# Bilinear field-pair interactions on gathered embeddings, feeding a three-layer dense head

A Trainium2 kernel in raw Bass, and a series of changes to it. Each change is traced through the code, then its result is given.

The batch of 1024 is handled in two halves of 512; for each half, 256 blocks in 64 quads multiply transposed embedding couples by pairwise kernels. GpSimd gathers embedding rows into `gathered`, PE transposes each couple into `couple_ps`, and ScalarE and VectorE, with GpSimd for some quads of `k_lo`, split the couples (`split`) and the kernel blocks (`k_hi`, `k_lo`) into a high and a low part for the F32R matmuls. VectorE multiplies each duo in `bil` by the partner embeddings into `prod`, and PE reduces the products with `sel_sb` into `z_ps`, which ScalarE copies to `z_sb`. SP streams `k_raw` chunks and places the dense rows in `z_sb`, and PE and ScalarE run the head layers. Rings of slots hold the intermediates, and counting semaphores order all engines.

## The inputs

The reference program's inputs, by name, type and shape:

~~~text
dense_ctx: float32 [1024, 16]
ids: int32 [1024, 32]
tbl_0: float32 [125000, 64]
tbl_1: float32 [125000, 64]
tbl_2: float32 [12500, 64]
tbl_3: float32 [1250, 64]
tbl_4: float32 [1000, 64]
tbl_5: float32 [1000, 64]
tbl_6: float32 [12500, 64]
tbl_7: float32 [1000, 64]
tbl_8: float32 [1250, 64]
tbl_9: float32 [1250, 64]
tbl_10: float32 [125000, 64]
tbl_11: float32 [12500, 64]
tbl_12: float32 [1250, 64]
tbl_13: float32 [1000, 64]
tbl_14: float32 [12500, 64]
tbl_15: float32 [1250, 64]
tbl_16: float32 [1250, 64]
tbl_17: float32 [1250, 64]
tbl_18: float32 [1000, 64]
tbl_19: float32 [1250, 64]
tbl_20: float32 [1250, 64]
tbl_21: float32 [1250, 64]
tbl_22: float32 [1250, 64]
tbl_23: float32 [1000, 64]
tbl_24: float32 [1000, 64]
tbl_25: float32 [1000, 64]
tbl_26: float32 [1250, 64]
tbl_27: float32 [12500, 64]
tbl_28: float32 [12500, 64]
tbl_29: float32 [1250, 64]
tbl_30: float32 [12500, 64]
tbl_31: float32 [1250, 64]
W_top1: float32 [512, 512]
b_top1: float32 [512]
W_top2: float32 [512, 256]
b_top2: float32 [256]
W_top3: float32 [256, 1]
L0_rec_kernel: float32 [64, 496, 64]
~~~

## The kernel

This version passes the check below.

~~~python
from contextlib import ExitStack
import numpy as np
import concourse.bass as bass
from concourse import mybir
F32 = mybir.dt.float32
F32R = mybir.dt.float32r
I32 = mybir.dt.int32
ALU = mybir.AluOpType
ACT = mybir.ActivationFunctionType
P = 128
BATCH, FIELDS, EMBED, DENSE = 1024, 32, 64, 16
HIDDEN1, HIDDEN2 = 512, 256
HALVES = 2
HB = BATCH // HALVES
SUBS = HB // P
TILES = BATCH // P
COUPLES = FIELDS // 2
BLOCKS = [(j, m) for j in range(1, FIELDS) for m in range((j + 1) // 2)]
NBLK = len(BLOCKS)
QUAD = 4
QUADS = NBLK // QUAD
DUOS = NBLK // 2
GROUP_QUADS = P // (2 * QUAD)
GROUPS = QUADS // GROUP_QUADS
CHUNK_QUADS = 4
CHUNKS = QUADS // CHUNK_QUADS
MT1, MT2 = HIDDEN1 // P, HIDDEN2 // P
K_RING, S_RING, E_RING, G_RING, Y_RING = 3, 6, 3, 8, 4
HI_AHEAD, LO_AHEAD = 3, 2
def pair_index(i, j):
    return i * (2 * FIELDS - i - 1) // 2 + j - i - 1
def z_row(q, s):
    g, r = divmod(q, GROUP_QUADS * QUAD)
    return g, 32 * (r % QUAD) + 2 * (r // QUAD) + s
LONE = [q for q, (j, m) in enumerate(BLOCKS) if 2 * m + 1 == j]
FIRST_BLOCK = [next(q for q, (j, _) in enumerate(BLOCKS) if j // 2 == m) for m in range(COUPLES)]
END_BLOCK = FIRST_BLOCK[1:] + [NBLK]
def couple_quad(h, m):
    need = h * QUADS + FIRST_BLOCK[m] // QUAD
    ahead = 0 if h == 0 and m < 6 else 2
    return max(need - ahead, 0)
COUPLES_AT = [[] for _ in range(HALVES * QUADS)]
for _h in range(HALVES):
    for _m in range(COUPLES):
        COUPLES_AT[couple_quad(_h, _m)].append((_h, _m))
def lo_by_pool(q):
    h, n = divmod(q, QUADS)
    return n >= 26 and n % 2 == 0 if h == 0 else n >= 24
def lo_count(q, pool):
    return sum(lo_by_pool(n) == pool for n in range(q + 1))
def gather_quad(n):
    return couple_quad(*divmod(n - G_RING, COUPLES)) + 1 if n >= G_RING else 0
GATHERS_AT = [[n for n in range(HALVES * COUPLES) if gather_quad(n) == q] for q in range(HALVES * QUADS)]
HEAD_AT = {QUADS + 3 + n: ("l1", n) for n in range(MT1)}
HEAD_AT |= {QUADS + 3 + MT1 + 2 + n: ("l2", n) for n in range(MT2)}
HEAD_AT[QUADS + 3 + MT1 + 2 + MT2 + 2] = ("l3", 0)
HEAD_STEPS = MT1 + MT2 + 1
def interaction_tower(nc, ids, tables, dense_rows, k_blocks, w1, b1, w2, b2, w3, ident, selector, y):
    ctx = ExitStack()
    with ctx:
        def sb(name, shape, dt=F32):
            return ctx.enter_context(nc.sbuf_tensor(name, shape, dt))
        def pb(name, shape):
            return ctx.enter_context(nc.psum_tensor(name, shape, F32))
        def sem(name):
            return ctx.enter_context(nc.semaphore(name))
        ids_sb = sb("ids_sb", [P, TILES, FIELDS], I32)
        ident_sb = sb("ident_sb", [P, P])
        sel_sb = sb("sel_sb", [P, GROUP_QUADS, 32])
        b1_sb = sb("b1_sb", [P, MT1])
        b2_sb = sb("b2_sb", [P, MT2])
        w1_sb = sb("w1_sb", [P, GROUPS, HIDDEN1])
        w2_sb = sb("w2_sb", [P, MT1, HIDDEN2])
        w3_sb = sb("w3_sb", [P, MT2])
        gathered = sb("gathered", [P, G_RING, SUBS, P])
        k_raw = sb("k_raw", [P, K_RING, CHUNK_QUADS, QUAD * P])
        k_hi = sb("k_hi", [P, S_RING, QUAD * P], F32R)
        k_lo = sb("k_lo", [P, S_RING, QUAD * P], F32R)
        emb = sb("emb", [P, HALVES, COUPLES, HB])
        split = sb("split", [P, E_RING, 2, HB], F32R)
        prod = sb("prod", [P, Y_RING, 2 * HB])
        z_sb = sb("z_sb", [P, GROUPS, HB])
        h1_sb = sb("h1_sb", [P, MT1, HB])
        h2_sb = sb("h2_sb", [P, MT2, HB])
        y_sb = sb("y_sb", [P, TILES])
        bil = [pb(f"bil{i}", [P, 2 * HB]) for i in range(2)]
        z_ps = [pb(f"z_ps{i}", [P, HB]) for i in range(2)]
        couple_ps = pb("couple_ps", [P, HB])
        head_ps = pb("head_ps", [P, HB])
        ids_loaded = sem("ids_loaded")
        consts_loaded = sem("consts_loaded")
        head_loaded = sem("head_loaded")
        couple_gathered = [sem(f"couple_gathered{i}") for i in range(G_RING)]
        k_loaded = [sem(f"k_loaded{i}") for i in range(K_RING)]
        couple_transposed = sem("couple_transposed")
        emb_kept = sem("emb_kept")
        emb_lo = sem("emb_lo")
        k_hi_ready = sem("k_hi_ready")
        k_lo_by_dve = sem("k_lo_by_dve")
        k_lo_by_pool = sem("k_lo_by_pool")
        block_done = sem("block_done")
        duo_multiplied = sem("duo_multiplied")
        quad_reduced = sem("quad_reduced")
        z_copied = sem("z_copied")
        dense_placed = [sem(f"dense_placed{g}") for g in range(GROUPS)]
        head_done = sem("head_done")
        head_kept = sem("head_kept")
        y_stored = sem("y_stored")
        def rows_placed(h, g):
            return 16 * (h + 1) * sum(z_row(q, 1)[0] == g for q in LONE)
        def wait_lo(engine, q):
            if lo_by_pool(q):
                engine.wait_ge(k_lo_by_pool, lo_count(q, True))
            else:
                engine.wait_ge(k_lo_by_dve, lo_count(q, False))
        block = ctx.enter_context(nc.Block())
        @block.sync
        def _(sp):
            sp.dma_start(ids_sb[:, :, :], ids.rearrange("(p t) f -> p t f", p=P)).then_inc(ids_loaded, 16)
            def load_chunk(n):
                if n >= K_RING:
                    last = (n - K_RING + 1) * CHUNK_QUADS - 1
                    sp.wait_ge(k_hi_ready, last + 1)
                    sp.wait_ge(k_lo_by_dve, lo_count(last, False))
                    if lo_count(last, True):
                        sp.wait_ge(k_lo_by_pool, lo_count(last, True))
                c = n % CHUNKS
                src = k_blocks[:, c * CHUNK_QUADS * QUAD * P:(c + 1) * CHUNK_QUADS * QUAD * P]
                for d in range(2):
                    dst = k_raw[d * EMBED:(d + 1) * EMBED, n % K_RING, :, :].rearrange("p q n -> p (q n)")
                    sp.dma_start(dst, src).then_inc(k_loaded[n % K_RING], 16)
            def place_dense(group):
                h, g = divmod(group, GROUPS)
                sp.wait_ge(z_copied, group + 1)
                for f, q in enumerate(LONE):
                    zg, row = z_row(q, 1)
                    if zg == g:
                        sp.dma_start(z_sb[row:row + 1, g, :], dense_rows[f:f + 1, h * HB:(h + 1) * HB])\
                          .then_inc(dense_placed[g], 16)
            load_chunk(0)
            sp.dma_start(ident_sb[:, :], ident).then_inc(consts_loaded, 16)
            sp.dma_start(sel_sb[:, :, :], selector.rearrange("p (k c) -> p k c", c=32)).then_inc(consts_loaded, 16)
            load_chunk(1)
            load_chunk(2)
            sp.dma_start(w1_sb[:, :, :], w1.rearrange("(g p) n -> p g n", p=P)).then_inc(head_loaded, 16)
            sp.dma_start(w2_sb[:, :, :], w2.rearrange("(g p) n -> p g n", p=P)).then_inc(head_loaded, 16)
            sp.dma_start(w3_sb[:, :], w3).then_inc(head_loaded, 16)
            sp.dma_start(b1_sb[:, :], b1).then_inc(head_loaded, 16)
            sp.dma_start(b2_sb[:, :], b2).then_inc(head_loaded, 16)
            for n in range(K_RING, HALVES * CHUNKS):
                group, left = divmod(n - 3, GROUP_QUADS // CHUNK_QUADS)
                if left == 0 and group >= 1:
                    place_dense(group - 1)
                load_chunk(n)
            place_dense(HALVES * GROUPS - 1)
            sp.wait_ge(head_kept, HALVES * HEAD_STEPS)
            sp.dma_start(y.rearrange("(p t) o -> p (t o)", p=P), y_sb[:, :]).then_inc(y_stored, 16)
            sp.wait_ge(y_stored, 16)
        @block.gpsimd
        def _(pool):
            def gather_couple(n):
                h, m = divmod(n, COUPLES)
                if n >= G_RING:
                    pool.wait_ge(couple_transposed, n - G_RING + 1)
                for s in range(2):
                    for t in range(SUBS):
                        f = 2 * m + s
                        pool.indirect_dma_start(
                            gathered[:, n % G_RING, t, s * EMBED:(s + 1) * EMBED], None, tables[f],
                            bass.IndirectOffsetOnAxis(ap=ids_sb[:, h * SUBS + t, f:f + 1], axis=0),
                        ).then_inc(couple_gathered[n % G_RING], 16)
            def split_lo(q):
                chunk = q // CHUNK_QUADS
                pool.wait_ge(k_hi_ready, q + 1)
                pool.tensor_tensor(k_lo[:, q % S_RING, :], k_raw[:, chunk % K_RING, q % CHUNK_QUADS, :],
                                   k_hi[:, q % S_RING, :].bitcast(F32), ALU.subtract).then_inc(k_lo_by_pool, 1)
            pool.wait_ge(ids_loaded, 16)
            for q in range(HALVES * QUADS):
                for n in GATHERS_AT[q]:
                    gather_couple(n)
                if q + LO_AHEAD < HALVES * QUADS and lo_by_pool(q + LO_AHEAD):
                    split_lo(q + LO_AHEAD)
        @block.scalar
        def _(act):
            def split_hi(q):
                chunk = q // CHUNK_QUADS
                act.wait_ge(k_loaded[chunk % K_RING], 32 * (chunk // K_RING + 1))
                if q >= S_RING:
                    act.wait_ge(block_done, QUAD * (q - S_RING + 1))
                act.activation(k_hi[:, q % S_RING, :], k_raw[:, chunk % K_RING, q % CHUNK_QUADS, :], ACT.Copy)\
                   .then_inc(k_hi_ready, 1)
            def keep_couple(h, m):
                n = h * COUPLES + m
                act.wait_ge(couple_transposed, n + 1)
                if n >= E_RING:
                    ph, pm = divmod(n - E_RING, COUPLES)
                    act.wait_ge(block_done, ph * NBLK + END_BLOCK[pm])
                act.activation(emb[:, h, m, :], couple_ps[:, :], ACT.Copy)
                if m > 0:
                    act.activation(split[0:EMBED, n % E_RING, 0, :], couple_ps[0:EMBED, :], ACT.Copy)
                act.activation(split[EMBED:P, n % E_RING, 1, :], couple_ps[EMBED:P, :], ACT.Copy).then_inc(emb_kept, 1)
            def copy_z(group):
                act.wait_ge(quad_reduced, (group + 1) * GROUP_QUADS)
                if group >= GROUPS:
                    act.wait_ge(head_done, (group // GROUPS - 1) * HEAD_STEPS + MT1)
                act.activation(z_sb[:, group % GROUPS, :], z_ps[group % 2][:, :], ACT.Copy).then_inc(z_copied, 1)
            def keep_head(h, kind, n, bank):
                step = {"l1": n, "l2": MT1 + n, "l3": MT1 + MT2}[kind]
                act.wait_ge(head_done, h * HEAD_STEPS + step + 1)
                if kind == "l1":
                    act.activation(h1_sb[:, n, :], bank, ACT.Relu, bias=b1_sb[:, n:n + 1]).then_inc(head_kept, 1)
                elif kind == "l2":
                    act.activation(h2_sb[:, n, :], bank, ACT.Relu, bias=b2_sb[:, n:n + 1]).then_inc(head_kept, 1)
                else:
                    act.activation(y_sb[:, h * SUBS:(h + 1) * SUBS], bank[:, 0:SUBS], ACT.Copy).then_inc(head_kept, 1)
            act.wait_ge(head_loaded, 16 * 5)
            for q in range(HI_AHEAD):
                split_hi(q)
            for q in range(HALVES * QUADS):
                for h, m in COUPLES_AT[q]:
                    keep_couple(h, m)
                if q + HI_AHEAD < HALVES * QUADS:
                    split_hi(q + HI_AHEAD)
                if q and q % GROUP_QUADS == 0:
                    copy_z(q // GROUP_QUADS - 1)
                if q in HEAD_AT:
                    keep_head(0, *HEAD_AT[q], head_ps[:, :])
            copy_z(HALVES * GROUPS - 1)
            for n in range(MT1):
                keep_head(HALVES - 1, "l1", n, bil[n // 2][:, n % 2 * HB:(n % 2 + 1) * HB])
            for n in range(MT2):
                keep_head(HALVES - 1, "l2", n, z_ps[n][:, :])
            keep_head(HALVES - 1, "l3", 0, head_ps[:, :])
        @block.vector
        def _(dve):
            def split_lo(q):
                chunk = q // CHUNK_QUADS
                dve.wait_ge(k_hi_ready, q + 1)
                dve.tensor_tensor(k_lo[:, q % S_RING, :], k_raw[:, chunk % K_RING, q % CHUNK_QUADS, :],
                                  k_hi[:, q % S_RING, :].bitcast(F32), ALU.subtract).then_inc(k_lo_by_dve, 1)
            def split_couple(h, m):
                n = h * COUPLES + m
                dve.wait_ge(emb_kept, n + 1)
                if m > 0:
                    dve.tensor_tensor(split[EMBED:P, n % E_RING, 0, :], emb[0:EMBED, h, m, :],
                                      split[0:EMBED, n % E_RING, 0, :].bitcast(F32), ALU.subtract)
                dve.tensor_tensor(split[0:EMBED, n % E_RING, 1, :], emb[EMBED:P, h, m, :],
                                  split[EMBED:P, n % E_RING, 1, :].bitcast(F32), ALU.subtract).then_inc(emb_lo, 1)
            def multiply(d):
                h, first = divmod(2 * d, NBLK)
                ma, mb = BLOCKS[first][1], BLOCKS[first + 1][1]
                dve.wait_ge(block_done, 2 * d + 2)
                if d >= Y_RING:
                    dve.wait_ge(quad_reduced, (d - Y_RING) // 2 + 1)
                dve.wait_ge(emb_kept, h * COUPLES + max(BLOCKS[first][0], BLOCKS[first + 1][0]) // 2 + 1)
                out = prod[:, d % Y_RING, :]
                if mb > ma:
                    dve.tensor_tensor(out.rearrange("p (b n) -> p b n", b=2),
                                      bil[d % 2][:, :].rearrange("p (b n) -> p b n", b=2),
                                      emb[:, h, ma:mb + 1:mb - ma, :], ALU.mult).then_inc(duo_multiplied, 1)
                else:
                    dve.tensor_tensor(out[:, 0:HB], bil[d % 2][:, 0:HB], emb[:, h, ma, :], ALU.mult)
                    dve.tensor_tensor(out[:, HB:2 * HB], bil[d % 2][:, HB:2 * HB], emb[:, h, mb, :], ALU.mult)\
                       .then_inc(duo_multiplied, 1)
            for q in range(LO_AHEAD):
                split_lo(q)
            for q in range(HALVES * QUADS):
                for h, m in COUPLES_AT[q]:
                    split_couple(h, m)
                multiply(2 * q)
                if q + LO_AHEAD < HALVES * QUADS and not lo_by_pool(q + LO_AHEAD):
                    split_lo(q + LO_AHEAD)
                multiply(2 * q + 1)
        @block.tensor
        def _(pe):
            def transpose_couple(h, m):
                n = h * COUPLES + m
                pe.wait_ge(couple_gathered[n % G_RING], 16 * 2 * SUBS * (n // G_RING + 1))
                if n:
                    pe.wait_ge(emb_kept, n)
                for t in range(SUBS):
                    last = pe.transpose(couple_ps[:, t * P:(t + 1) * P], gathered[:, n % G_RING, t, :], ident_sb[:, :])
                last.then_inc(couple_transposed, 1)
            def bilinear(b):
                h, q = divmod(b, NBLK)
                j, _ = BLOCKS[q]
                n = h * COUPLES + j // 2
                quad, at = divmod(b, QUAD)
                if at == 0:
                    wait_lo(pe, quad)
                if q == 0 or BLOCKS[q - 1][0] // 2 != j // 2:
                    pe.wait_ge(emb_lo, n + 1)
                if b % 2 == 0 and b >= 4:
                    pe.wait_ge(duo_multiplied, b // 2 - 1)
                out = bil[b // 2 % 2][:, b % 2 * HB:(b % 2 + 1) * HB]
                moving = split[:, n % E_RING, j % 2, :]
                cols = slice(at * P, (at + 1) * P)
                pe.matmul(out, k_hi[:, quad % S_RING, cols], moving, start=True, stop=False)
                pe.matmul(out, k_lo[:, quad % S_RING, cols], moving, start=False, stop=True).then_inc(block_done, 1)
            def reduce_quad(q):
                group, k = divmod(q, GROUP_QUADS)
                pe.wait_ge(duo_multiplied, 2 * q + 2)
                if k == 0 and group >= 2:
                    pe.wait_ge(z_copied, group - 1)
                for c in range(QUAD):
                    d = 2 * q + c // 2
                    last = pe.matmul(z_ps[group % 2][32 * c:32 * (c + 1), :], sel_sb[:, k, :],
                                     prod[:, d % Y_RING, c % 2 * HB:(c % 2 + 1) * HB],
                                     start=k == 0, stop=k == GROUP_QUADS - 1, tile_position=(0, 32 * c))
                last.then_inc(quad_reduced, 1)
            def head(h, kind, n, bank):
                before = h * HEAD_STEPS
                if kind == "l1":
                    if h == 0:
                        pe.wait_ge(head_kept, before + n)
                    for g in range(GROUPS):
                        pe.wait_ge(z_copied, h * GROUPS + g + 1)
                        pe.wait_ge(dense_placed[g], rows_placed(h, g))
                        last = pe.matmul(bank, w1_sb[:, g, n * P:(n + 1) * P], z_sb[:, g, :],
                                         start=g == 0, stop=g == GROUPS - 1)
                elif kind == "l2":
                    pe.wait_ge(head_kept, before + MT1 + (n if h == 0 else 0))
                    for g in range(MT1):
                        last = pe.matmul(bank, w2_sb[:, g, n * P:(n + 1) * P], h1_sb[:, g, :],
                                         start=g == 0, stop=g == MT1 - 1)
                else:
                    pe.wait_ge(head_kept, before + MT1 + MT2)
                    for t in range(SUBS):
                        for g in range(MT2):
                            last = pe.matmul(bank[:, t:t + 1], h2_sb[:, g, t * P:(t + 1) * P], w3_sb[:, g:g + 1],
                                             start=g == 0, stop=g == MT2 - 1)
                last.then_inc(head_done, 1)
            pe.wait_ge(consts_loaded, 32)
            for q in range(HALVES * QUADS):
                for h, m in COUPLES_AT[q]:
                    transpose_couple(h, m)
                for b in range(QUAD * q, QUAD * (q + 1)):
                    bilinear(b)
                if q:
                    reduce_quad(q - 1)
                if q in HEAD_AT:
                    head(0, *HEAD_AT[q], head_ps[:, :])
            reduce_quad(HALVES * QUADS - 1)
            pe.wait_ge(duo_multiplied, HALVES * DUOS)
            for n in range(MT1):
                head(HALVES - 1, "l1", n, bil[n // 2][:, n % 2 * HB:(n % 2 + 1) * HB])
            for n in range(MT2):
                head(HALVES - 1, "l2", n, z_ps[n][:, :])
            head(HALVES - 1, "l3", 0, head_ps[:, :])
def kernel(**inputs):
    import concourse.bacc as bacc
    from concourse.bass_utils import run_bass_kernel_spmd
    get = {k: np.asarray(v) for k, v in inputs.items()}
    k = get["L0_rec_kernel"]
    k_blocks = np.zeros((EMBED, NBLK, 2, EMBED), k.dtype)
    for q, (j, m) in enumerate(BLOCKS):
        for s in range(2):
            if 2 * m + s < j:
                k_blocks[:, q, s] = k[:, pair_index(2 * m + s, j)]
    order = np.zeros((GROUPS, P), np.int64)
    for q, (j, m) in enumerate(BLOCKS):
        for s in range(2):
            i = 2 * m + s
            order[z_row(q, s)] = pair_index(i, j) if i < j else FIELDS * (FIELDS - 1) // 2 + LONE.index(q)
    selector = np.zeros((P, GROUP_QUADS, 32), np.float32)
    for n in range(GROUP_QUADS):
        for s in range(2):
            selector[s * EMBED:(s + 1) * EMBED, n, 2 * n + s] = 1.0
    dense = get["dense_ctx"].reshape(P, TILES, DENSE).transpose(2, 1, 0).reshape(DENSE, BATCH)
    arrays = {
        "ids": get["ids"],
        "dense_rows": dense,
        "k_blocks": k_blocks.reshape(EMBED, -1),
        "w1": get["W_top1"][order.ravel()],
        "b1": get["b_top1"].reshape(MT1, P).T,
        "w2": get["W_top2"],
        "b2": get["b_top2"].reshape(MT2, P).T,
        "w3": get["W_top3"].reshape(MT2, P).T,
        "ident": np.eye(P, dtype=np.float32),
        "selector": selector.reshape(P, -1),
    }
    arrays |= {f"tbl_{f}": get[f"tbl_{f}"] for f in range(FIELDS)}
    arrays = {f"in_{name}": np.ascontiguousarray(a) for name, a in arrays.items()}
    nc = bacc.Bacc("TRN2", target_bir_lowering=False, num_devices=1)
    aps = {name[3:]: nc.dram_tensor(name, a.shape, mybir.dt.from_np(a.dtype), kind="ExternalInput").ap()
           for name, a in arrays.items()}
    y = nc.dram_tensor("out_y", (BATCH, 1), F32, kind="ExternalOutput").ap()
    tables = [aps.pop(f"tbl_{f}") for f in range(FIELDS)]
    interaction_tower(nc, tables=tables, y=y, **aps)
    r = run_bass_kernel_spmd(nc, [arrays], core_ids=[0])
    return r.results[0]["out_y"]
~~~

## The check

Each version is built for the chip and then run in the instruction-level simulator with its race detector on. The run must end, and the outputs must be finite and agree with the reference within bounds. A version can fail by a data race (a PSUM bank conflict among them), a semaphore race, a deadlock, NaN or inf, wrong values, a read of memory that it has not written, or a refusal by the build. The simulator fills memory that was never written with NaN and refuses most reads of bytes that still belong to an earlier tile.

## Change 1, to the kernel above

~~~diff
--- before.py
+++ after.py
@@ -214,13 +214,13 @@
                 else:
                     act.activation(y_sb[:, h * SUBS:(h + 1) * SUBS], bank[:, 0:SUBS], ACT.Copy).then_inc(head_kept, 1)
             act.wait_ge(head_loaded, 16 * 5)
-            for q in range(HI_AHEAD):
-                split_hi(q)
+            split_hi(0)
+            split_hi(1)
             for q in range(HALVES * QUADS):
                 for h, m in COUPLES_AT[q]:
                     keep_couple(h, m)
-                if q + HI_AHEAD < HALVES * QUADS:
-                    split_hi(q + HI_AHEAD)
+                if q + 2 < HALVES * QUADS:
+                    split_hi(q + 2)
                 if q and q % GROUP_QUADS == 0:
                     copy_z(q // GROUP_QUADS - 1)
                 if q in HEAD_AT:
~~~

The scalar engine now runs `split_hi` two quads ahead of its main loop instead of three, with the priming calls and the loop offset both changed. Two things are to be checked: whether each `split_lo`, on either engine, can get its `k_hi_ready` count without a circular wait, and whether `keep_couple`'s `block_done` wait at the turn of the halves needs only quads whose `split_hi` was issued earlier.

ScalarE issues `split_hi(0)` and `split_hi(1)` ahead of the loop, and `split_hi(q + 2)` in pass q after that pass's `keep_couple` calls. VectorE's priming calls need `k_hi_ready` at 1 and 2. In pass q, VectorE or GpSimd runs `split_lo(q + 2)`, which needs q + 3, the number of splits ScalarE has issued by then. `split_hi(q + 2)` waits for 4(q − 3) blocks, the end of quad q − 4. VectorE's preceding `multiply(2 * q)` needs only quad q, whose `k_lo` came in pass q − 2. Every wait therefore leads to earlier work.

At the turn, `keep_couple(1, 2)` runs in pass 63 with n = 18 and needs 256 blocks, while quads 0 to 62 give 252. The other four are quad 63, and `split_hi(63)` was issued in pass 61. Its `bilinear(254)` needs `duo_multiplied` at 126, from VectorE's pass 62, where `split_lo(64)` needs `split_hi(64)` of ScalarE's pass 62. `keep_couple(1, 3)` in pass 64 needs 257, one block of quad 64. Every other couple needs no more than the blocks before its pass.

Verdict: it passes the check.

Result: the version passed the check.

## Change 2, on top of change 1

~~~diff
--- before.py
+++ after.py
@@ -43,14 +43,6 @@
 for _h in range(HALVES):
     for _m in range(COUPLES):
         COUPLES_AT[couple_quad(_h, _m)].append((_h, _m))
-def lo_by_pool(q):
-    h, n = divmod(q, QUADS)
-    return n >= 26 and n % 2 == 0 if h == 0 else n >= 24
-def lo_count(q, pool):
-    return sum(lo_by_pool(n) == pool for n in range(q + 1))
-def gather_quad(n):
-    return couple_quad(*divmod(n - G_RING, COUPLES)) + 1 if n >= G_RING else 0
-GATHERS_AT = [[n for n in range(HALVES * COUPLES) if gather_quad(n) == q] for q in range(HALVES * QUADS)]
 HEAD_AT = {QUADS + 3 + n: ("l1", n) for n in range(MT1)}
 HEAD_AT |= {QUADS + 3 + MT1 + 2 + n: ("l2", n) for n in range(MT2)}
 HEAD_AT[QUADS + 3 + MT1 + 2 + MT2 + 2] = ("l3", 0)
@@ -96,8 +88,7 @@
         emb_kept = sem("emb_kept")
         emb_lo = sem("emb_lo")
         k_hi_ready = sem("k_hi_ready")
-        k_lo_by_dve = sem("k_lo_by_dve")
-        k_lo_by_pool = sem("k_lo_by_pool")
+        k_lo_ready = sem("k_lo_ready")
         block_done = sem("block_done")
         duo_multiplied = sem("duo_multiplied")
         quad_reduced = sem("quad_reduced")
@@ -108,22 +99,14 @@
         y_stored = sem("y_stored")
         def rows_placed(h, g):
             return 16 * (h + 1) * sum(z_row(q, 1)[0] == g for q in LONE)
-        def wait_lo(engine, q):
-            if lo_by_pool(q):
-                engine.wait_ge(k_lo_by_pool, lo_count(q, True))
-            else:
-                engine.wait_ge(k_lo_by_dve, lo_count(q, False))
         block = ctx.enter_context(nc.Block())
         @block.sync
         def _(sp):
             sp.dma_start(ids_sb[:, :, :], ids.rearrange("(p t) f -> p t f", p=P)).then_inc(ids_loaded, 16)
             def load_chunk(n):
                 if n >= K_RING:
-                    last = (n - K_RING + 1) * CHUNK_QUADS - 1
-                    sp.wait_ge(k_hi_ready, last + 1)
-                    sp.wait_ge(k_lo_by_dve, lo_count(last, False))
-                    if lo_count(last, True):
-                        sp.wait_ge(k_lo_by_pool, lo_count(last, True))
+                    sp.wait_ge(k_hi_ready, (n - K_RING + 1) * CHUNK_QUADS)
+                    sp.wait_ge(k_lo_ready, (n - K_RING + 1) * CHUNK_QUADS)
                 c = n % CHUNKS
                 src = k_blocks[:, c * CHUNK_QUADS * QUAD * P:(c + 1) * CHUNK_QUADS * QUAD * P]
                 for d in range(2):
@@ -158,28 +141,19 @@
             sp.wait_ge(y_stored, 16)
         @block.gpsimd
         def _(pool):
-            def gather_couple(n):
-                h, m = divmod(n, COUPLES)
-                if n >= G_RING:
-                    pool.wait_ge(couple_transposed, n - G_RING + 1)
-                for s in range(2):
-                    for t in range(SUBS):
-                        f = 2 * m + s
-                        pool.indirect_dma_start(
-                            gathered[:, n % G_RING, t, s * EMBED:(s + 1) * EMBED], None, tables[f],
-                            bass.IndirectOffsetOnAxis(ap=ids_sb[:, h * SUBS + t, f:f + 1], axis=0),
-                        ).then_inc(couple_gathered[n % G_RING], 16)
-            def split_lo(q):
-                chunk = q // CHUNK_QUADS
-                pool.wait_ge(k_hi_ready, q + 1)
-                pool.tensor_tensor(k_lo[:, q % S_RING, :], k_raw[:, chunk % K_RING, q % CHUNK_QUADS, :],
-                                   k_hi[:, q % S_RING, :].bitcast(F32), ALU.subtract).then_inc(k_lo_by_pool, 1)
             pool.wait_ge(ids_loaded, 16)
-            for q in range(HALVES * QUADS):
-                for n in GATHERS_AT[q]:
-                    gather_couple(n)
-                if q + LO_AHEAD < HALVES * QUADS and lo_by_pool(q + LO_AHEAD):
-                    split_lo(q + LO_AHEAD)
+            for h in range(HALVES):
+                for m in range(COUPLES):
+                    n = h * COUPLES + m
+                    if n >= G_RING:
+                        pool.wait_ge(couple_transposed, n - G_RING + 1)
+                    for s in range(2):
+                        for t in range(SUBS):
+                            f = 2 * m + s
+                            pool.indirect_dma_start(
+                                gathered[:, n % G_RING, t, s * EMBED:(s + 1) * EMBED], None, tables[f],
+                                bass.IndirectOffsetOnAxis(ap=ids_sb[:, h * SUBS + t, f:f + 1], axis=0),
+                            ).then_inc(couple_gathered[n % G_RING], 16)
         @block.scalar
         def _(act):
             def split_hi(q):
@@ -237,7 +211,7 @@
                 chunk = q // CHUNK_QUADS
                 dve.wait_ge(k_hi_ready, q + 1)
                 dve.tensor_tensor(k_lo[:, q % S_RING, :], k_raw[:, chunk % K_RING, q % CHUNK_QUADS, :],
-                                  k_hi[:, q % S_RING, :].bitcast(F32), ALU.subtract).then_inc(k_lo_by_dve, 1)
+                                  k_hi[:, q % S_RING, :].bitcast(F32), ALU.subtract).then_inc(k_lo_ready, 1)
             def split_couple(h, m):
                 n = h * COUPLES + m
                 dve.wait_ge(emb_kept, n + 1)
@@ -262,14 +236,13 @@
                     dve.tensor_tensor(out[:, 0:HB], bil[d % 2][:, 0:HB], emb[:, h, ma, :], ALU.mult)
                     dve.tensor_tensor(out[:, HB:2 * HB], bil[d % 2][:, HB:2 * HB], emb[:, h, mb, :], ALU.mult)\
                        .then_inc(duo_multiplied, 1)
-            for q in range(LO_AHEAD):
-                split_lo(q)
+            split_lo(0)
             for q in range(HALVES * QUADS):
                 for h, m in COUPLES_AT[q]:
                     split_couple(h, m)
                 multiply(2 * q)
-                if q + LO_AHEAD < HALVES * QUADS and not lo_by_pool(q + LO_AHEAD):
-                    split_lo(q + LO_AHEAD)
+                if q + 1 < HALVES * QUADS:
+                    split_lo(q + 1)
                 multiply(2 * q + 1)
         @block.tensor
         def _(pe):
@@ -287,7 +260,7 @@
                 n = h * COUPLES + j // 2
                 quad, at = divmod(b, QUAD)
                 if at == 0:
-                    wait_lo(pe, quad)
+                    pe.wait_ge(k_lo_ready, quad + 1)
                 if q == 0 or BLOCKS[q - 1][0] // 2 != j // 2:
                     pe.wait_ge(emb_lo, n + 1)
                 if b % 2 == 0 and b >= 4:
~~~

All `split_lo` work moves to the vector engine, one quad ahead and counted by a single `k_lo_ready`, and the Pool queue keeps only the gathers, in plain order. Two things are to be checked: whether `split_lo(q + 1)`, issued between the two `multiply` calls, always precedes what PE needs to let those calls proceed, and whether `load_chunk` refills `k_raw` only after both readers finish.

`multiply(2 * q)` waits for 4q + 2 blocks and `multiply(2 * q + 1)` for 4q + 4, so neither needs a block past quad q. PE enters quad q on `pe.wait_ge(k_lo_ready, quad + 1)`, which `split_lo(q)` satisfies from VectorE's pass q − 1, or from ahead of the loop for q = 0. The two even blocks of quad q need `duo_multiplied` at 2q − 1 and 2q, both from pass q − 1. `split_lo(q + 1)` needs `k_hi_ready` at q + 2, and ScalarE issues `split_hi(q + 1)` in its pass q − 1. Even `keep_couple(1, 2)` in pass 63, which needs all 256 blocks, relies on `split_hi(63)` of pass 61 and `split_lo(63)` of VectorE's pass 62. No circle forms.

`load_chunk(n)` overwrites the slot of chunk n − 3, whose last quad is 4(n − 2) − 1. `split_hi` and `split_lo` read `k_raw`, and each reading instruction adds one per quad, in quad order. Both waits ask for `(n - K_RING + 1) * CHUNK_QUADS`, which is 4(n − 2), so both readers have finished that quad. After `ids_loaded`, the gathers wait only for `couple_transposed`.

Verdict: it passes the check.

Result: the version passed the check.

## Change 3, to the kernel above

~~~diff
--- before.py
+++ after.py
@@ -262,8 +262,7 @@
                     dve.tensor_tensor(out[:, 0:HB], bil[d % 2][:, 0:HB], emb[:, h, ma, :], ALU.mult)
                     dve.tensor_tensor(out[:, HB:2 * HB], bil[d % 2][:, HB:2 * HB], emb[:, h, mb, :], ALU.mult)\
                        .then_inc(duo_multiplied, 1)
-            for q in range(LO_AHEAD):
-                split_lo(q)
+            split_lo(0)
             for q in range(HALVES * QUADS):
                 for h, m in COUPLES_AT[q]:
                     split_couple(h, m)
~~~

The vector engine's priming loop over `LO_AHEAD` quads becomes the single call `split_lo(0)`, while the main loop keeps its `LO_AHEAD` offset. Two things are to be checked: whether every quad's `k_lo` slot is written by a `split_lo` before `bilinear` reads it, and whether the increments of `k_lo_by_dve` match the `lo_count` values that `wait_lo` and `load_chunk` wait for.

Ahead of the loop VectorE now splits quad 0 alone. In pass q the loop calls `split_lo(q + LO_AHEAD)`, so pass 0 handles quad 2, pass 1 quad 3, and so on. `lo_by_pool(1)` is false, so GpSimd does not take quad 1 either. Slot 1 of `k_lo` is first written for quad 7.

`wait_lo(pe, 1)` waits for `k_lo_by_dve` at `lo_count(1, False)` = 2. VectorE's increments are `split_lo(0)` to 1 and `split_lo(2)` to 2, the latter in pass 0 after `multiply(0)`. The count is thus met by the wrong quad. Once `emb_lo` reaches 3 and `duo_multiplied` 1, `bilinear(4)` runs its second matmul on `k_lo[:, 1, 0:128]`, which holds no written data.

The counts hold a second fault. Quad 25 waits for 26, which only `split_lo(27)` in pass 25 supplies, behind `multiply(50)`, which waits for quad 25's own blocks. PE reaches quad 1 long before that circle, so the read of the unwritten `k_lo` slot comes first.

Verdict: it reads memory that it has not written, or goes out of bounds.

Result: the version read memory that it had not written, or went out of bounds.

~~~text
RuntimeError: Attempt to read data for sbuf tensor k_lo (id: 17) accessed memory that's uninitialized
~~~

## Change 4, on top of change 2

~~~diff
--- before.py
+++ after.py
@@ -25,8 +25,7 @@
 CHUNK_QUADS = 4
 CHUNKS = QUADS // CHUNK_QUADS
 MT1, MT2 = HIDDEN1 // P, HIDDEN2 // P
-K_RING, S_RING, E_RING, G_RING, Y_RING = 3, 6, 3, 8, 4
-HI_AHEAD, LO_AHEAD = 3, 2
+K_RING, S_RING, E_RING, G_RING, Y_RING = 3, 4, 3, 3, 4
 def pair_index(i, j):
     return i * (2 * FIELDS - i - 1) // 2 + j - i - 1
 def z_row(q, s):
@@ -93,12 +92,13 @@
         duo_multiplied = sem("duo_multiplied")
         quad_reduced = sem("quad_reduced")
         z_copied = sem("z_copied")
-        dense_placed = [sem(f"dense_placed{g}") for g in range(GROUPS)]
+        dense_placed = sem("dense_placed")
         head_done = sem("head_done")
         head_kept = sem("head_kept")
         y_stored = sem("y_stored")
-        def rows_placed(h, g):
-            return 16 * (h + 1) * sum(z_row(q, 1)[0] == g for q in LONE)
+        def rows_placed(group):
+            h, g = divmod(group, GROUPS)
+            return 16 * (h * DENSE + sum(z_row(q, 1)[0] <= g for q in LONE))
         block = ctx.enter_context(nc.Block())
         @block.sync
         def _(sp):
@@ -119,7 +119,7 @@
                     zg, row = z_row(q, 1)
                     if zg == g:
                         sp.dma_start(z_sb[row:row + 1, g, :], dense_rows[f:f + 1, h * HB:(h + 1) * HB])\
-                          .then_inc(dense_placed[g], 16)
+                          .then_inc(dense_placed, 16)
             load_chunk(0)
             sp.dma_start(ident_sb[:, :], ident).then_inc(consts_loaded, 16)
             sp.dma_start(sel_sb[:, :, :], selector.rearrange("p (k c) -> p k c", c=32)).then_inc(consts_loaded, 16)
@@ -288,7 +288,7 @@
                         pe.wait_ge(head_kept, before + n)
                     for g in range(GROUPS):
                         pe.wait_ge(z_copied, h * GROUPS + g + 1)
-                        pe.wait_ge(dense_placed[g], rows_placed(h, g))
+                        pe.wait_ge(dense_placed, rows_placed(h * GROUPS + g))
                         last = pe.matmul(bank, w1_sb[:, g, n * P:(n + 1) * P], z_sb[:, g, :],
                                          start=g == 0, stop=g == GROUPS - 1)
                 elif kind == "l2":
~~~

`S_RING` becomes four and `G_RING` three, and the per-group `dense_placed` semaphores become one, awaited at cumulative counts from `rows_placed`. Two things are to be checked: whether `split_hi`'s `block_done` wait protects both `k_hi` and `k_lo` at the shorter ring, and whether a `dense_placed` count reached in `head` proves that the rows of that very group have landed in `z_sb`.

`split_hi(q)` waits for `QUAD * (q - S_RING + 1)` blocks, now the end of quad q − 4, the previous user of slot q % 4. The increment sits on `bilinear`'s second matmul, which reads `k_lo`, and PE matmuls complete in program order, so both reads are over. `split_lo(q)` follows `k_hi_ready` at q + 1, so `k_lo` is covered too.

`LONE` puts 8 rows in group 0, then 3, 2 and 3, and each row's DMA adds 16 to the single `dense_placed`. `place_dense` waits only for `z_copied`, so SP issues the rows of groups 1 to 3 without a wait on `dense_placed` for group 0's rows. In pass 67 the first `head` step waits for `rows_placed(0)` = 16 · 8 = 128 and then reads `z_sb[:, 0, :]`.

By the Trainium skill's page "DMA: Bandwidth & Descriptors", DMAs in flight on one semaphore fill each other's counts, because each DMA engine posts its own increments. Seven rows of group 0 and one of group 1 also make 128. No wait on `dense_placed` orders these increments, so a count of 128 can stand for more than one set of rows.

Verdict: it fails with a semaphore race.

Result: the version failed with a semaphore race.

~~~text
SemaphoreRace: PE (I-4234) waits for semaphore $118 dense_placed >= 128, which can be met by SP (I-83) (incremented it to 16), SP (I-84) (incremented it to 32), SP (I-85) (incremented it to 48), SP (I-86) (incremented it to 64), SP (I-87) (incremented it to 80), SP (I-88) (incremented it to 96), SP (I-89) (incremented it to 112), SP (I-90) (incremented it to 128) and also by SP (I-108) (incremented it to 144), SP (I-109) (incremented it to 160), SP (I-110) (incremented it to 176), SP (I-128) (incremented it to 192), SP (I-129) (incremented it to 208), SP (I-147) (incremented it to 224), SP (I-148) (incremented it to 240), SP (I-149) (incremented it to 256): on hardware the wait may pass after either.
~~~

## Change 5, on top of change 2

~~~diff
--- before.py
+++ after.py
@@ -25,8 +25,7 @@
 CHUNK_QUADS = 4
 CHUNKS = QUADS // CHUNK_QUADS
 MT1, MT2 = HIDDEN1 // P, HIDDEN2 // P
-K_RING, S_RING, E_RING, G_RING, Y_RING = 3, 6, 3, 8, 4
-HI_AHEAD, LO_AHEAD = 3, 2
+K_RING, S_RING, E_RING, G_RING, Y_RING = 3, 4, 3, 3, 4
 def pair_index(i, j):
     return i * (2 * FIELDS - i - 1) // 2 + j - i - 1
 def z_row(q, s):
~~~

`S_RING` goes from six to four and `G_RING` from eight to three, and the constants `HI_AHEAD` and `LO_AHEAD` are deleted. Two things are to be checked: whether `split_hi`'s `block_done` wait keeps both `k_hi` and `k_lo` slots from being overwritten before `bilinear` has read them, and whether the gathers' `couple_transposed` waits and PE's `couple_gathered` waits can all be met with three slots.

`split_hi(q)` waits for `QUAD * (q - S_RING + 1)` = 4(q − 3) blocks, that is, through quad q − 4, which last used slot q % 4. `block_done` is raised by the second matmul of `bilinear`, the one reading `k_lo`. The Trainium skill's TensorE page states that matmuls complete in program order, so the `k_hi` read is finished too. `split_lo(q)` writes `k_lo` only after `k_hi_ready` reaches q + 1, behind the same wait. In pass q, `split_hi(q + 2)` needs quad q − 2 finished, whose `k_lo` came from VectorE's pass q − 3, so the wait can be met. The leads are the literals `q + 2` and `q + 1`, so the deleted constants are not needed.

Gather n waits for `couple_transposed` at n − 2, which the transposes of couple n − 3, the former user of slot n % 3, satisfy. Its eight DMAs add 128, and PE's transpose of n waits for 128(n // 3 + 1) on that slot. GpSimd issues couples 0 to 31 in the order in which PE transposes them, so each wait points to an earlier couple, and no later couple's increments can mix into a pending count.

Verdict: it passes the check.

Result: the version passed the check.

## Change 6, to the kernel above

~~~diff
--- before.py
+++ after.py
@@ -25,8 +25,8 @@
 CHUNK_QUADS = 4
 CHUNKS = QUADS // CHUNK_QUADS
 MT1, MT2 = HIDDEN1 // P, HIDDEN2 // P
-K_RING, S_RING, E_RING, G_RING, Y_RING = 3, 6, 3, 8, 4
-HI_AHEAD, LO_AHEAD = 3, 2
+K_RING, S_RING, E_RING, G_RING, Y_RING, B_RING = 3, 6, 4, 8, 4, 3
+HI_AHEAD, LO_AHEAD, LOAD_AHEAD = 3, 2, 7
 def pair_index(i, j):
     return i * (2 * FIELDS - i - 1) // 2 + j - i - 1
 def z_row(q, s):
@@ -35,9 +35,11 @@
 LONE = [q for q, (j, m) in enumerate(BLOCKS) if 2 * m + 1 == j]
 FIRST_BLOCK = [next(q for q, (j, _) in enumerate(BLOCKS) if j // 2 == m) for m in range(COUPLES)]
 END_BLOCK = FIRST_BLOCK[1:] + [NBLK]
+EARLY0 = {m: 0 for m in range(6)}
+EARLY1 = {0: 9, 1: 6, 2: 5, 3: 3, 4: 4, 5: 4, 6: 4, 7: 4}
 def couple_quad(h, m):
     need = h * QUADS + FIRST_BLOCK[m] // QUAD
-    ahead = 0 if h == 0 and m < 6 else 2
+    ahead = (EARLY0 if h == 0 else EARLY1).get(m, 3)
     return max(need - ahead, 0)
 COUPLES_AT = [[] for _ in range(HALVES * QUADS)]
 for _h in range(HALVES):
~~~

`E_RING` grows to four, `couple_quad` takes its lead from the tables `EARLY0` and `EARLY1`, and the constants `B_RING` and `LOAD_AHEAD` are added. Two things are to be checked: whether `keep_couple`'s `block_done` wait can be met at every quad that `couple_quad` now assigns, and whether all SBUF buffers, with `split` at its new depth, fit together in the usable bytes of a partition.

`keep_couple` now waits for the end of couple n − 4, which for couple m of a half is block (m + 1)². In half 0, couples 6 and 15, which are not in `EARLY0` and take the default lead of 3, fall in passes 6 and 53 and need 9 and 144 blocks, against 24 and 212 issued by PE in earlier passes. With `EARLY1`, n = 16, 17 and 18 fall in passes 55, 58 and 60 and need 169, 196 and 225, against 220, 232 and 240. n = 19 in pass 63 needs 256 against 252, the rest being quad 63, whose `split_hi` came in pass 60 and `split_lo` in pass 61. n = 20 in pass 64 needs 257, one block of quad 64, split in passes 61 and 62 and needing `duo_multiplied` at 127 from pass 63. From n = 21, 260 against 264, earlier passes suffice again. Every wait can be met.

Per partition, `emb` takes 65,536 bytes, `k_raw` 24,576, `k_hi` and `k_lo` 12,288 each, and `gathered`, `prod` and the four-slot `split` 16,384 each. With weights, head buffers and small tensors the sum is 200,256 bytes. The Trainium skill's SBUF page gives about 208 KiB usable, 212,992 bytes, so everything fits.

Verdict: it passes the check.

Result: the version passed the check.
